# A change to a kernel

A Trainium2 kernel in raw Bass. Each change is traced through the code before it is run; then its result is given, and at the end why.

## The inputs

From the reference program:

~~~python
kernel_name = 'mk_xattn_ffn_d1_seqx_r8_7d802f'
~~~

The reference program's inputs, by name, type and shape:

~~~text
x: float32 [8, 56, 128]
ctx_768: float32 [8, 1500, 96]
L0_xattn_Wq: float32 [128, 512]
L0_xattn_Wk: float32 [96, 512]
L0_xattn_Wv: float32 [96, 512]
L0_xattn_Wout: float32 [512, 128]
L0_xattn_bout: float32 [128]
L0_ffn_clip_x: float32 [1]
L0_ffn_clip_down: float32 [1]
L0_ffn_w_gate: float32 [352, 128]
L0_ffn_w_up: float32 [352, 128]
L0_ffn_w_down: float32 [128, 352]
~~~

## The kernel

This version passes the check below. Parts that the changes do not touch are left out, as marked.

~~~python
import concourse.bass as bass
from concourse import mybir
from contextlib import ExitStack
F32 = mybir.dt.float32
F32R = mybir.dt.float32r
BF16 = mybir.dt.bfloat16
I8 = mybir.dt.int8
ACT = mybir.ActivationFunctionType
ALU = mybir.AluOpType
AX = mybir.AxisListType
B, S, D = 8, 56, 128
M, C = 1500, 96
H, DH = 8, 64
F = 352
KT = 125
T = M // KT
HQ = H * S
G = 4
GQ = HQ // G
MC = 500
NM = M // MC
CHUNKS = G * NM
PAIRS = B // 2
TOK = 2 * S
ALLTOK = B * S
LAG = 3
NATIVE = (5, 11)
SPLIT = tuple(t for t in range(T) if t not in NATIVE)
NS, NN = len(SPLIT), len(NATIVE)
HALF_S = NS // 2
FIRST_CHUNK_PLAN = (0, 1, 1, 1, 1, 1, 1, 2, 2, 2)
FULL_HEADS = 3
HP = H // 2
RING = 4
SCALE = DH ** -0.5
EPS = 1e-5
QMAX = 127.0
HALVES = [slice(0, ALLTOK // 2), slice(ALLTOK // 2, ALLTOK)]
FT = [(0, 128), (128, 128), (256, 96)]
def chunks_at(b, t):
    if t >= T - 2:
        return [(b + 2, t - (T - 2))] if b + 2 < B else []
    if b + 1 >= B:
        return []
    if b == 0:
        return [(1, c) for c in range(sum(FIRST_CHUNK_PLAN[:t]), sum(FIRST_CHUNK_PLAN[:t + 1]))]
    return [(b + 1, t + 2)]
def splits_before(n):
    return NS * (n // T) + sum(t < n % T for t in SPLIT)
def program(nc, x_d, ctxT_d, ctx_d, wqT_d, wkT_d, wvT_d, wout_d, misc_d, wg_d, wu_d, wd_d, out_d):
    stack = ExitStack()
    with stack:
        def sb(name, shape, dt=F32):
            return stack.enter_context(nc.sbuf_tensor(name, shape, dt))
        def ps(name, cols=512, dt=F32):
            return stack.enter_context(nc.psum_tensor(name, [128, cols], dt))
        def sem(name):
            return stack.enter_context(nc.semaphore(name))
        ident = sb("ident", [128, 128])
# ... lines 60 to 63 left out
        wvo = sb("wvo", [C, 2, HP, D])
        misc = sb("misc", [128, D + 2])
        sig127 = sb("sig127", [128, 2])
        ident_sig = [sb(f"ident_sig{k}", [128, 128]) for k in range(2)]
        x_in = sb("x_in", [TOK, PAIRS, D])
        xb = sb("xb", [TOK, PAIRS, D])
# ... lines 70 to 74 left out
        minus_half = sb("minus_half", [TOK, PAIRS])
# ... lines 76 to 78 left out
        x1 = sb("x1", [TOK, PAIRS, D])
        xh = sb("xh", [TOK, PAIRS, D])
        stats2, mv2 = sb("stats2", [TOK, 6]), sb("mv2", [TOK, 2])
        veps2, rstd2, nt2 = sb("veps2", [TOK, 1]), sb("rstd2", [TOK, 1]), sb("nt2", [TOK, 1])
        q_hi = sb("q_hi", [C + 1, B, HQ], F32R)
        q_lo = sb("q_lo", [C, B, HQ], F32R)
        ctxT_in = [sb(f"ctxT_in{p}", [C, M]) for p in range(2)]
        ctxT_hi = [sb(f"ctxT_hi{p}", [C + 1, M], F32R) for p in range(3)]
# ... lines 87 to 97 left out
        inv_t = sb("inv_t", [C, HQ // 32])
        inv = sb("inv", [C, HQ])
        attn = sb("attn", [C, H, 2, S])
        wg, wu = sb("wg", [128, 3, D]), sb("wu", [128, 3, D])
        wd = sb("wd", [D, F])
        wg_q, wu_q = sb("wg_q", [128, 3, D], BF16), sb("wu_q", [128, 3, D], BF16)
        wd_q = sb("wd_q", [D, F], BF16)
# ... lines 105 to 108 left out
        wscale, winv = sb("wscale", [128, 7]), sb("winv", [128, 7])
        xmax = sb("xmax", [TOK, PAIRS])
        xmax1 = sb("xmax1", [TOK, 1])
        xs = sb("xs", [128, 3])
        xscale = sb("xscale", [128, 6])
# ... lines 114 to 128 left out
        p_n = ps("p_n", NM * 512)
        p_s = [p_sw[:, 512 * i:512 * i + 512] for i in range(2)]
        p_mb = [p_m[:, 512 * i:512 * i + 512] for i in range(NM)]
        p_nb = [p_n[:, 512 * i:512 * i + 512] for i in range(NM)]
        p_o, p_x = p_nb[0:2], p_nb[2]
# ... lines 134 to 141 left out
        xh_banks = [p_o[0], p_s[1]]
        y_banks = [p_o[0], p_o[1]]
        names = """
            x0_loaded x_loaded vo_loaded misc_loaded ffn_loaded filler_made warm_made ident_made consts_made ones_made
            ln_step ln0_step pow_made xn_made xnT_made xnT_copied wqk_made wqk_copied wvo_made wvo_copied clip_exp clip_step
            first_q_made first_q_hi_made first_q_full_made ctxT0_hi_made ctxT0_rest_made ctxT1_hi_made first_ctxT_lo_made first_ctx_hi_made
            first_q_lo_made first_chunk_made first_max_made xn0_made shift_made xb_made q_made q_hi_made q_full_made q_lo_made last_q_lo_made row_made ctxT_hi_made ctxT_lo_made ctx_hi_made ctx_lo_made
            max_scored chunk_max_made max_made scored exp_made lo_made pv_done norm_step attn_made last_attn_made
            projected x1_made x1_kept ln2_step veps2_made pow2_made x_centred xh_made
            w_step w_quantised sig_spread wT_made wT_copied
            xhT_made x1T_made x1T_copied xmax3_step xmax_step xmax_spread xscale_made x8_made x_quantised
            gate_made up_made up2_made silu_made h_made last_h_made h_step hmax_ready hmax_spread hs_made
# ... lines 154 to 164 left out
        def key_piece(k):
            return slice(k * MC, (k + 1) * MC)
        def wait_ctxT_hi(eng, b, k):
            if b == 0 and k == 0:
                eng.wait_ge(s.ctxT0_hi_made, 1)
            elif b == 0:
                eng.wait_ge(s.ctxT0_rest_made, k)
            elif b == 1:
                eng.wait_ge(s.ctxT1_hi_made, k + 1)
            else:
                eng.wait_ge(s.ctxT_hi_made, NM * (b - 2) + k + 1)
        def wait_ctxT_lo(eng, b):
            if b == 0:
                eng.wait_ge(s.first_ctxT_lo_made, NM)
            else:
                eng.wait_ge(s.ctxT_lo_made, NM * b)
        def wait_ctxT_in(eng, b):
            if b % 2:
                eng.wait_ge(ctxT_loaded[1], 16 * (b // 2 + 1))
            else:
                eng.wait_ge(ctxT_loaded[0], 16 * (b // 2))
        @block.sync
        def _(sp):
            def load_ctxT(b):
                sp.dma_start(ctxT_in[b % 2][:, :], ctxT_d[b, :, :]).then_inc(ctxT_loaded[b % 2], 16)
            def load_ctx(b):
                sp.dma_start(ctx_in[b % 2][:, :, :].rearrange("k t c -> k (t c)"), ctx_d[b, :, 0:NS * C])\
                    .then_inc(ctx_loaded[b % 2], 16)
            def load_nat(b):
                sp.dma_start(ctx_nat[b % 2][:, :, 0:C],
                             ctx_d[b, :, NS * C:T * C].rearrange("k (t c) -> k t c", c=C)).then_inc(nat_loaded[b % 2], 16)
            def move_max(b, g):
                sp.wait_ge(s.max_made, G * (b - 1) + g + 1)
                sp.dma_start(q_hi[C:C + 1, b, g * GQ:(g + 1) * GQ].bitcast(F32),
                             maxima[b % 2][:, g:g + 1]).then_inc(max_moved[b % 2], 16)
# ... lines 200 to 240 left out
        def _(pool):
# ... lines 242 to 280 left out
            for n in range(T * B):
# ... lines 282 to 305 left out
                if n == T + 11:
                    pool.tensor_copy(ident16[:, :], ident[:, :]).then_inc(s.ident_made, 1)
                    pool.wait_ge(s.ident_made, 3)
                if b % 2 and b >= 3 and t == 1:
                    pool.wait_ge(s.veps2_made, (b - 1) // 2)
                    pool.tensor_tensor(rstd2[:, :], veps2[:, :], minus_half[:, 0:1], ALU.pow)\
                        .then_inc(s.pow2_made, 1)
            pool.wait_ge(s.veps2_made, PAIRS)
            pool.tensor_tensor(rstd2[:, :], veps2[:, :], minus_half[:, 0:1], ALU.pow).then_inc(s.pow2_made, 1)
            pool.wait_ge(s.silu_made, 3)
            pool.wait_ge(s.up2_made, 1)
# ... lines 317 to 319 left out
        def _(act):
# ... lines 321 to 324 left out
            for k in range(2):
# ... lines 326 to 329 left out
                if k == 0:
                    act.wait_ge(s.xnT_made, 1)
                    act.activation(xnT[:, 0:TOK], p_mb[2][:, 0:TOK], ACT.Copy, scale=-0.5).then_inc(s.xnT_copied, 1)
            for g in range(2):
                act.wait_ge(s.first_q_made, g + 1)
                act.activation(q_hi[0:C, 0, g * GQ:(g + 1) * GQ], first_q[g], ACT.Copy).then_inc(s.first_q_hi_made, 1)
            act.wait_ge(s.first_q_made, G)
            act.activation(q_hi[0:C, 0, 2 * GQ:HQ], p_x[0:C, 0:2 * GQ], ACT.Copy).then_inc(s.first_q_hi_made, 2)
            act.activation(e_full[0:C, 0, 2 * GQ:HQ], p_x[0:C, 0:2 * GQ], ACT.Copy).then_inc(s.first_q_full_made, 1)
            for g in range(2):
# ... lines 340 to 347 left out
            def row_copy(k, cols):
                act.wait_ge(s.row_made, k + 1)
                act.activation(q_hi[C:C + 1, 0, cols], row_banks[3 * k][C:C + 1, cols], ACT.Copy)\
                    .then_inc(max_moved[0], 8 * G)
            def split_q(h):
                q_psum = q_banks[h][0:C, S:ALLTOK]
                act.wait_ge(s.q_made, h + 1)
                act.activation(q_hi[0:C, 1:B, h * S:(h + 1) * S], q_psum.rearrange("p (b i) -> p b i", i=S), ACT.Copy)\
                    .then_inc(s.q_hi_made, 1)
                if h < FULL_HEADS:
                    act.activation(q_full[h], q_psum, ACT.Copy).then_inc(s.q_full_made, 1)
            def ctxT1_hi(k):
                if k == 0:
                    wait_ctxT_in(act, 1)
                act.activation(ctxT_hi[1][0:C, key_piece(k)], ctxT_in[1][:, key_piece(k)], ACT.Copy)\
                    .then_inc(s.ctxT1_hi_made, 1)
# ... lines 364 to 370 left out
            def split_ctxT_hi(b, k):
                if k == 0:
                    wait_ctxT_in(act, b)
                    if b >= 3:
                        act.wait_ge(s.scored, T * (b - 2))
                act.activation(ctxT_hi[b % 3][0:C, key_piece(k)], ctxT_in[b % 2][:, key_piece(k)], ACT.Copy)\
                    .then_inc(s.ctxT_hi_made, 1)
            def split_ctx_hi(b, k):
                if k == 0:
                    act.wait_ge(ctx_loaded[b % 2], 16 * (b // 2 + 1))
                    if b >= 2:
                        act.wait_ge(s.pv_done, T * (b - 1))
                tiles = slice(k * HALF_S, (k + 1) * HALF_S)
                act.activation(ctx_hi[b % 2][:, tiles, 0:C], ctx_in[b % 2][:, tiles, :], ACT.Copy)\
                    .then_inc(s.ctx_hi_made, 1)
            for n in range(T * B):
# ... lines 387 to 395 left out
                if b == 1 and t == 2:
                    act.wait_ge(s.misc_loaded, 16)
                    act.activation(sig127[:, :], misc[:, D:D + 2], ACT.Exp, scale=-1.0).then_inc(s.clip_exp, 1)
                act.wait_ge(s.scored, n + 1)
                if n >= RING:
# ... lines 401 to 418 left out
            for k in range(2):
                act.activation(ident_sig[k][:, :], ident[:, :], ACT.Copy, scale=sig127[:, k:k + 1])\
                    .then_inc(s.sig_spread, 1)
            for k, dst in enumerate((wgT[:, :], wuT[:, :], wdT[:, :, :])):
                src = p_mb[k].bitcast(BF16)
                act.wait_ge(s.wT_made, k + 1)
                if k < 2:
                    act.activation(dst, src[:, 0:F], ACT.Copy).then_inc(s.wT_copied, 1)
                else:
                    act.activation(dst[:, 0:2, :], src[:, 0:2 * D].rearrange("p (f n) -> p f n", n=D), ACT.Copy)
                    act.activation(dst[0:96, 2, :], src[0:96, 2 * D:3 * D], ACT.Copy).then_inc(s.wT_copied, 1)
            act.activation(warm[:, :], sig127[0:1, :], ACT.Silu)
            act.wait_ge(s.x1T_made, 1)
            act.activation(x1T[:, :], p_s[0][:, 0:ALLTOK], ACT.Copy).then_inc(s.x1T_copied, 1)
            act.wait_ge(s.xmax_step, 6)
            others = HALVES[1]
            act.activation(x8[:, others], xh_banks[1][:, others], ACT.Copy, scale=xs[:, 2:3]).then_inc(s.x8_made, 1)
            act.wait_ge(s.xscale_made, 1)
            for k, cols in enumerate(HALVES):
                act.wait_ge(s.gate_made, k + 1)
# ... lines 439 to 446 left out
            act.wait_ge(s.gate_made, 4)
            act.activation(silu[:, 1, :], g_banks[1][:, 0:ALLTOK], ACT.Silu, scale=xscale[:, 1:2]).then_inc(s.silu_made, 1)
            act.wait_ge(s.h_made, 4)
            act.wait_ge(s.hs_made, 1)
            act.activation(h8[:, 1, :], hh[:, 1, 0:ALLTOK], ACT.Copy, scale=hs[:, 2:3]).then_inc(s.h8_made, 1)
            act.wait_ge(s.h8_made, 1)
            act.activation(hq[:, 1, :], h8[:, 1, :], ACT.Copy).then_inc(s.h1_quantised, 1)
            act.wait_ge(s.y_step, 3)
            act.dma_start(out_d[:, HALVES[1]], y[:, HALVES[1]]).then_inc(s.out_stored, 16)
        @block.vector
        def _(dve):
# ... lines 458 to 491 left out
            def first_chunk(k):
                dve.wait_ge(s.max_scored, k + 1)
                dve.reduce_max(chunk_max[:, 0, k:k + 1], p_mb[k][0:GQ, 0:MC], AX.X).then_inc(s.first_chunk_made, 1)
# ... lines 495 to 503 left out
            def first_max(g):
                dve.wait_ge(s.max_scored, NM * (g + 1))
                banks = (p_m, p_n)[g % 2][0:GQ, :].rearrange("p (k c) -> p k c", k=NM)
                dve.reduce_max(maxima[0][:, g:g + 1], banks[:, :, 0:MC], AX.XY).then_inc(s.first_max_made, 1)
            def split_q_lo(h):
                dve.wait_ge(s.q_hi_made, h + 1)
                heads_q = slice(h * S, (h + 1) * S)
                dve.tensor_tensor(q_lo[:, 1:B, heads_q],
                                  q_banks[h][0:C, S:ALLTOK].rearrange("p (b i) -> p b i", i=S),
                                  q_hi[0:C, 1:B, heads_q], ALU.subtract).then_inc(s.last_q_lo_made, 1)
            def split_ctxT_lo(b, k):
                wait_ctxT_hi(dve, b, k)
                if k == 0 and b >= 2:
                    dve.wait_ge(s.scored, T * (b - 1))
                dve.tensor_tensor(ctxT_lo[b % 2][:, key_piece(k)], ctxT_in[b % 2][:, key_piece(k)],
                                  ctxT_hi[b % 3][0:C, key_piece(k)], ALU.subtract).then_inc(s.ctxT_lo_made, 1)
            def split_ctx_lo(b, k):
                if b == 0:
                    dve.wait_ge(s.first_ctx_hi_made, 1)
                else:
                    dve.wait_ge(s.ctx_hi_made, 2 * (b - 1) + k + 1)
                if k == 0 and b >= 2:
                    dve.wait_ge(s.pv_done, T * (b - 1))
                tiles = slice(k * HALF_S, (k + 1) * HALF_S)
                dve.tensor_tensor(ctx_lo[b % 2][:, tiles, :], ctx_in[b % 2][:, tiles, :], ctx_hi[b % 2][:, tiles, 0:C],
                                  ALU.subtract).then_inc(s.ctx_lo_made, 1)
            def chunk(b, c):
                dve.wait_ge(s.max_scored, CHUNKS * b + c + 1)
                dve.reduce_max(chunk_max[:, c // NM, c % NM:c % NM + 1], p_mb[c % NM][0:GQ, 0:MC], AX.X)\
                    .then_inc(s.chunk_max_made, 1)
            def group(b, g):
                dve.wait_ge(s.chunk_max_made, CHUNKS * (b - 1) + NM * g + NM)
                dve.reduce_max(maxima[b % 2][:, g:g + 1], chunk_max[:, g, :], AX.X).then_inc(s.max_made, 1)
            for g in range(1, G):
                first_max(g)
            def normalise(b, par, step):
                done = 5 * b
                if step == 0:
                    dve.wait_ge(s.pv_done, T * b + T)
                    dve.transpose(den_t[:, :], p_o[par][C:128, 0:HQ]).then_inc(s.norm_step, 1)
                elif step == 1:
                    dve.wait_ge(s.norm_step, done + 1)
# ... lines 546 to 551 left out
                        .then_inc(s.norm_step, 1)
                else:
                    dve.wait_ge(s.norm_step, done + 5)
                    dve.tensor_tensor(attn[:, :, par, :], p_o[par][0:C, 0:HQ].rearrange("p (h i) -> p h i", i=S),
                                      inv[:, :].rearrange("p (h i) -> p h i", i=S), ALU.mult)\
                        .then_inc(s.attn_made, 1)
            def normalise_last():
                step = norm_half
                n_blocks = HQ // 64
                halves = [(k, slice(k * (HQ // 2), (k + 1) * (HQ // 2)), slice(k * n_blocks, (k + 1) * n_blocks),
                           slice(k * (H // 2), (k + 1) * (H // 2))) for k in range(2)]
                def columns(k, cols, blocks, heads):
                    dve.transpose(den_t[:, cols], p_o[1][C:128, cols]).then_inc(step[k], 1)
                def invert():
                    for k in range(2):
                        dve.wait_ge(step[k], 1)
                    for r in range(0, C, 32):
                        dve.reciprocal(inv_t[r:r + 32, :], den_t[:, :].rearrange("p (k j) -> p k j", j=32)[:, :, 0])\
                            .then_inc(step[0], 1)
                def rows(k, cols, blocks, heads):
                    dve.wait_ge(step[0], 4)
                    dve.transpose(inv[:, cols], inv_t[:, blocks].unsqueeze(2).to_broadcast([C, n_blocks, 32]))\
                        .then_inc(step[k], 1)
                def scale(k, cols, blocks, heads):
                    dve.wait_ge(step[k], 5 - 3 * k)
                    dve.tensor_tensor(attn[:, heads, 1, :], p_o[1][0:C, cols].rearrange("p (h i) -> p h i", i=S),
                                      inv[:, cols].rearrange("p (h i) -> p h i", i=S), ALU.mult)\
                        .then_inc(s.last_attn_made, 1)
                dve.wait_ge(s.pv_done, T * B)
                columns(*halves[0])
                columns(*halves[1])
                invert()
                for half in halves:
                    rows(*half)
                    scale(*half)
            def residual(p, step):
                if step == 0:
                    dve.wait_ge(s.projected, p + 1)
                    if p == 0:
                        dve.wait_ge(s.xb_made, 1)
                    dve.tensor_tensor(x1_now[:, :], p_x[0:TOK, 0:D],
                                      xb[:, p, :], ALU.add)\
                        .then_inc(s.x1_made, 1)
                elif step == 1:
                    dve.wait_ge(s.x1_made, p + 1)
                    dve.bn_stats(stats2[:, :], x1_now[:, :]).then_inc(s.ln2_step, 1)
                elif step == 2:
                    dve.wait_ge(s.ln2_step, 4 * p + 1)
                    dve.tensor_scalar(x1[:, p, :], x1_now[:, :], 1.0, None, ALU.mult).then_inc(s.x1_kept, 1)
                    dve.bn_aggr(mv2[:, :], stats2[:, :]).then_inc(s.ln2_step, 1)
                else:
                    dve.wait_ge(s.ln2_step, 4 * p + 2)
                    dve.tensor_scalar(veps2[:, :], mv2[:, 1:2], EPS, None, ALU.add).then_inc(s.veps2_made, 1)
            def layernorm2(p):
                dve.tensor_scalar(x1_now[:, :], x1_now[:, :], mv2[:, 0:1], None, ALU.subtract)\
                    .then_inc(s.x_centred, 1)
                dve.wait_ge(s.pow2_made, p + 1)
                newton_one(dve, rstd2[:, :], nt2[:, :], veps2[:, :], s.ln2_step, 4 * p + 2)
                dve.wait_ge(s.x_centred, p + 1)
                dve.tensor_scalar(xh[:, p, :], x1_now[:, :], rstd2[:, :], -0.5, ALU.mult, ALU.mult).then_inc(s.xh_made, 1)
            def quantise_weights():
                dve.wait_ge(s.ffn_loaded, 80)
                for k, w in ((0, wg), (3, wu)):
                    dve.reduce_max(wmax[:, k:k + 2], w[:, 0:2, :], AX.X, apply_absolute_value=True)
                    dve.reduce_max(wmax[0:96, k + 2:k + 3], w[0:96, 2, :], AX.X, apply_absolute_value=True)
                dve.reduce_max(wmax[:, 6:7], wd[:, :], AX.X, apply_absolute_value=True).then_inc(s.w_step, 1)
                dve.wait_ge(s.w_step, 2)
                dve.tensor_scalar(wscale[:, :], wmax[:, :], 1.0 / QMAX, None, ALU.mult).then_inc(s.w_step, 1)
                dve.wait_ge(s.w_step, 3)
                dve.reciprocal(winv[:, :], wscale[:, :]).then_inc(s.w_step, 1)
                dve.wait_ge(s.w_step, 4)
                jobs = [(w[0:fn, f, :], q[0:fn, f, :], winv[0:fn, k + f:k + f + 1], slice((k + f) * D, (k + f + 1) * D))
                        for k, w, q in ((0, wg, wg_q), (3, wu, wu_q)) for f, (_, fn) in enumerate(FT)]
                jobs += [(wd[:, :], wd_q[:, :], winv[:, 6:7], slice(6 * D, 6 * D + F))]
                for w, q, r, cols in jobs:
                    dve.tensor_scalar(w8[0:w.shape[0], cols], w, r, None, ALU.mult).then_inc(s.w_step, 1)
                for n, (w, q, r, cols) in enumerate(jobs):
                    dve.wait_ge(s.w_step, 5 + n)
                    dve.tensor_copy(q, w8[0:w.shape[0], cols]).then_inc(s.w_quantised, 1)
            for b in range(B):
# ... lines 632 to 635 left out
                for t in range(T):
# ... lines 637 to 663 left out
                        split_ctx_lo(1, 0)
                    if b == 1 and t == 0:
                        split_ctx_lo(1, 1)
                    if b % 2 == 0 and b and t >= T - 3:
                        for step in ((0,), (1,), (2, 3))[t - (T - 3)]:
                            residual((b - 2) // 2, step)
                    if b % 2 and b >= 3 and t == 9:
                        layernorm2((b - 3) // 2)
                if b == B - 1:
                    quantise_weights()
            dve.reduce_max(xmax[:, 0:3], xh[:, 0:3, :], AX.X, apply_absolute_value=True).then_inc(s.xmax3_step, 1)
            dve.wait_ge(s.xmax3_step, 1)
            dve.reduce_max(xmax[:, 2:3], xmax[:, 0:3], AX.X).then_inc(s.xmax_step, 1)
            normalise_last()
            dve.wait_ge(s.projected, PAIRS)
            dve.bn_stats(stats2[:, :], p_x[0:TOK, 0:D]).then_inc(s.ln2_step, 1)
            dve.wait_ge(s.ln2_step, 4 * PAIRS - 3)
            dve.bn_aggr(mv2[:, :], stats2[:, :]).then_inc(s.ln2_step, 1)
            dve.wait_ge(s.ln2_step, 4 * PAIRS - 2)
            dve.tensor_scalar(veps2[:, :], mv2[:, 1:2], EPS, None, ALU.add).then_inc(s.veps2_made, 1)
            dve.tensor_scalar(x1_now[:, :], p_x[0:TOK, 0:D], mv2[:, 0:1], None, ALU.subtract).then_inc(s.xmax_step, 1)
            dve.wait_ge(s.xmax_step, 2)
            dve.reduce_max(xmax1[:, :], x1_now[:, :], AX.X, apply_absolute_value=True).then_inc(s.xmax_step, 1)
            dve.wait_ge(s.pow2_made, PAIRS)
            newton_one(dve, rstd2[:, :], nt2[:, :], veps2[:, :], s.ln2_step, 4 * (PAIRS - 1) + 2)
            dve.tensor_scalar(xmax[:, 3:4], xmax1[:, :], rstd2[:, :], -0.5, ALU.mult, ALU.mult).then_inc(s.xmax_step, 1)
            dve.tensor_scalar(xh[:, PAIRS - 1, :], x1_now[:, :], rstd2[:, :], -0.5, ALU.mult, ALU.mult)\
                .then_inc(s.xh_made, 1)
            dve.tensor_copy(x1[:, PAIRS - 1, :], p_x[0:TOK, 0:D]).then_inc(s.x1_kept, 1)
            dve.wait_ge(s.xmax_spread, 1)
            dve.reduce_max(xs[:, 1:2], p_mb[0][:, 0:2 * TOK], AX.X).then_inc(s.xmax_step, 1)
            dve.wait_ge(s.xmax_step, 5)
            dve.reciprocal(xs[:, 2:3], xs[:, 1:2]).then_inc(s.xmax_step, 1)
            dve.tensor_scalar(xscale[:, :], wscale[:, 0:6], xs[:, 1:2], None, ALU.mult).then_inc(s.xscale_made, 1)
            own, others = HALVES
            dve.wait_ge(s.xmax_step, 6)
            dve.wait_ge(s.xhT_made, 1)
            dve.tensor_scalar(x8[:, own], xh_banks[0][:, own], xs[:, 2:3], None, ALU.mult).then_inc(s.xmax_step, 1)
            dve.wait_ge(s.xmax_step, 7)
            dve.tensor_copy(xq[:, own], x8[:, own]).then_inc(s.x_quantised, 1)
            dve.wait_ge(s.x8_made, 1)
            dve.tensor_copy(xq[:, others], x8[:, others]).then_inc(s.x_quantised, 1)
            def multiply(f, cols, n_silu, n_up):
                fn = FT[f][1]
                dve.wait_ge(s.up_made, n_up)
                dve.wait_ge(s.silu_made, n_silu)
                dve.scalar_tensor_tensor(hh[0:fn, f, cols], u_banks[f][0:fn, cols], xscale[0:fn, 3 + f:4 + f],
                                         silu[0:fn, f, cols], ALU.mult, ALU.mult).then_inc(s.h_made, 1)
            def largest(k, f):
                fn = FT[f][1]
                dve.reduce_max(hh[0:fn, 1, ALLTOK + k:ALLTOK + k + 1], hh[0:fn, f, 0:ALLTOK], AX.X,
                               apply_absolute_value=True).then_inc(s.h_step, 1)
            multiply(0, own, 1, 1)
            multiply(0, others, 2, 1)
# ... lines 718 to 725 left out
            dve.wait_ge(s.h_step, 2)
            dve.reduce_max(hmax1[:, :], hh[:, 1, :], AX.X, apply_absolute_value=True).then_inc(s.hmax_ready, 1)
            dve.wait_ge(s.hmax_spread, 1)
            dve.reduce_max(hs[:, 1:2], p_o[0][:, 0:128], AX.X).then_inc(s.h_step, 1)
# ... lines 730 to 746 left out
        def _(pe):
            def busy(n, bank):
                for _ in range(n):
                    pe.matmul(bank[:, :], filler[:, :].to_broadcast([128, 128]),
                              filler[:, :].to_broadcast([128, 512]), start=True, stop=True)
# ... lines 752 to 783 left out
            def max_chunk(b, c):
                g, k = c // NM, c % NM
                if g == 0:
                    wait_ctxT_hi(pe, b, k)
                if b == 1 and k == 0:
                    pe.wait_ge(s.q_hi_made, 2 * g + 2)
                if b == 1 and c < 2:
                    pe.wait_ge(s.last_q_lo_made, c + 2)
                done = CHUNKS * (b - 1) + c - NM + 1
                if done > 0:
                    pe.wait_ge(s.chunk_max_made, done)
                pe.matmul(p_mb[k][0:GQ, 0:MC], q_hi[0:C, b, g * GQ:(g + 1) * GQ],
                          ctxT_hi[b % 3][0:C, key_piece(k)], start=True, stop=True).then_inc(s.max_scored, 1)
            def scores(n):
                b, t = divmod(n, T)
                if t == 0:
                    wait_ctxT_lo(pe, b)
                    if b == 0:
                        pe.wait_ge(s.first_q_lo_made, 1)
                        pe.wait_ge(s.q_full_made, FULL_HEADS)
                if n == 1:
                    pe.wait_ge(s.last_q_lo_made, 1)
                if n >= 2:
                    pe.wait_ge(s.exp_made, 2 * (n - 1))
                keys = slice(t * KT, (t + 1) * KT)
                o = p_s[n % 2][0:KT, 0:HQ]
                pe.matmul(o, ctxT_lo[b % 2][:, keys], q_hi[0:C, b, :], start=True, stop=False)
                pe.matmul(o, ctxT_hi[b % 3][0:C, keys], q_lo[:, b, :], start=False, stop=False)
                if t == 0:
                    pe.wait_ge(max_moved[b % 2], 16 * G * (b // 2 + 1))
                pe.matmul(o, ctxT_hi[b % 3][:, keys], q_hi[:, b, :], start=False, stop=True).then_inc(s.scored, 1)
            def weighted(n):
                b, t = divmod(n, T)
                k, o = n % RING, p_o[b % 2]
                if t == 0:
                    if b == 1:
                        pe.wait_ge(s.last_q_lo_made, H - FULL_HEADS)
                    elif b >= 2:
                        pe.wait_ge(s.attn_made, b - 1)
                    if b == 2:
                        pe.wait_ge(s.wvo_copied, 2)
                if t in NATIVE:
                    j = NATIVE.index(t)
                    if j == 0:
                        pe.wait_ge(nat_loaded[b % 2], 16 * (b // 2 + 1))
                    pe.wait_ge(s.exp_made, 2 * n + 2)
                    pe.matmul(o[:, 0:HQ], ctx_nat[b % 2][:, j, :], e_full[:, k, :], start=(t == 0), stop=(t == T - 1),
                              skip_group_check=True).then_inc(s.pv_done, 1)
                    return
                j = SPLIT.index(t)
                if j % HALF_S == 0:
                    pe.wait_ge(s.ctx_lo_made, 2 * b + j // HALF_S + 1)
                pe.wait_ge(s.exp_made, 2 * n + 1)
                pe.matmul(o[:, 0:HQ], ctx_hi[b % 2][:, j, :], e_hi[:, k, :], start=(t == 0), stop=False,
                          skip_group_check=True)
                pe.matmul(o[0:C, 0:HQ], ctx_lo[b % 2][:, j, :], e_hi[:, k, :], start=False, stop=False,
                          skip_group_check=True)
                pe.wait_ge(s.lo_made, splits_before(n) + 1)
                pe.matmul(o[:, 0:HQ], ctx_hi[b % 2][:, j, :], e_lo[:, k, :], start=False, stop=(t == T - 1),
                          skip_group_check=True).then_inc(s.pv_done, 1)
            def project(p):
                pe.wait_ge(s.attn_made, 2 * p + 2)
                for h in range(H):
                    last = pe.matmul(p_x[0:TOK, 0:D], attn[:, h, :, :].rearrange("c b i -> c (b i)"), wvo[:, h % 2, h // 2, :],
                                     start=(h == 0), stop=(h == H - 1))
                last.then_inc(s.projected, 1)
            def project_last(p):
                pe.wait_ge(s.x1_made, p)
                pe.matmul(p_x[0:TOK, 0:D], ident[0:TOK, 0:TOK], xb[:, p, :], start=True, stop=False)
                for h in range(H):
                    pe.wait_ge(s.last_attn_made, 1 + h // 4)
                    last = pe.matmul(p_x[0:TOK, 0:D], attn[:, h, :, :].rearrange("c b i -> c (b i)"), wvo[:, h % 2, h // 2, :],
                                     start=False, stop=(h == H - 1))
                last.then_inc(s.projected, 1)
            def weights_vo():
                pe.wait_ge(s.vo_loaded, 32)
                pe.wait_ge(s.attn_made, 1)
                for j in range(HP):
                    for k, bank in enumerate((p_o[0], p_x)):
                        rows = slice(k * DH, (k + 1) * DH)
                        last = pe.matmul(bank[0:C, j * D:(j + 1) * D], wvT[rows, j, :], wout[rows, j, :],
                                         start=True, stop=True)
                last.then_inc(s.wvo_made, 1)
            def transpose_weights(k):
                o = p_mb[k].bitcast(BF16)
                for f, (f0, fn) in enumerate(FT):
                    if k < 2:
                        last = pe.transpose(o[:, f0:f0 + fn], (wg_q, wu_q)[k][0:fn, f, :], ident16[0:fn, 0:fn])
                    else:
                        last = pe.transpose(o[0:fn, f * D:(f + 1) * D], wd_q[:, f0:f0 + fn], ident16[:, :])
                last.then_inc(s.wT_made, 1)
            def query(h):
                if h < 2:
                    pe.wait_ge(s.first_q_full_made, 3)
                    pe.wait_ge(s.xnT_copied, 2)
                elif h < 4:
                    pe.wait_ge(s.q_full_made, h - 1)
                elif h < 6:
                    pe.wait_ge(s.first_max_made, G - 1)
                else:
                    pe.wait_ge(s.first_max_made, G)
                pe.matmul(q_banks[h][0:C, S:ALLTOK], wqk[:, h % 2, h // 2, :], xnT[:, S:ALLTOK], start=True, stop=True)\
                    .then_inc(s.q_made, 1)
            def row(g):
                return pe.matmul(row_banks[g][C:C + 1, g * GQ:(g + 1) * GQ], maxima[0][:, g:g + 1], ident[0:GQ, 0:GQ],
                                 start=True, stop=True)
# ... lines 890 to 909 left out
            for g in range(G - 1):
                if g == 0:
                    pe.wait_ge(s.first_max_made, G - 1)
                last = row(g)
            last.then_inc(s.row_made, 1)
            query(4)
            pe.wait_ge(s.ones_made, 3)
            pe.wait_ge(s.first_max_made, G)
            row(G - 1).then_inc(s.row_made, 1)
            for n in range(T * B):
# ... lines 920 to 926 left out
                scores(n)
                for nb, c in chunks_at(b, t):
                    max_chunk(nb, c)
                if b % 2 == 0 and b and t == 8:
                    project((b - 2) // 2)
                if b == 0 and t < 3:
                    query(5 + t)
# ... lines 934 to 936 left out
                    weighted(n - LAG)
            for n in range(T * B - LAG, T * B):
                weighted(n)
            pe.wait_ge(s.w_quantised, 7)
            for k in range(3):
                transpose_weights(k)
            pe.wait_ge(s.xh_made, PAIRS - 1)
            pe.wait_ge(s.x1_kept, PAIRS - 1)
            for p in range(PAIRS - 1):
                pe.transpose(xh_banks[p // 2][:, p * TOK:(p + 1) * TOK], xh[:, p, :], ident[0:TOK, 0:TOK])
                pe.transpose(p_s[0][:, p * TOK:(p + 1) * TOK], x1[:, p, :], ident[0:TOK, 0:TOK])
            pe.wait_ge(s.wT_copied, 3)
            pe.wait_ge(s.xmax_step, 1)
            pe.wait_ge(s.sig_spread, 2)
            pe.matmul(p_mb[0][:, 0:TOK], xmax[:, 2:3].to_broadcast([TOK, 128]), ident_sig[0][0:TOK, 0:TOK],
                      start=True, stop=True)
            busy(3, p_mb[1])
            project_last(PAIRS - 1)
            busy(10, p_mb[1])
            pe.wait_ge(s.xmax_step, 4)
            pe.matmul(p_mb[0][:, TOK:2 * TOK], xmax[:, 3:4].to_broadcast([TOK, 128]), ident_sig[0][0:TOK, 0:TOK],
                      start=True, stop=True).then_inc(s.xmax_spread, 1)
            pe.wait_ge(s.xh_made, PAIRS)
            pe.transpose(xh_banks[1][:, (PAIRS - 1) * TOK:PAIRS * TOK], xh[:, PAIRS - 1, :], ident[0:TOK, 0:TOK])\
                .then_inc(s.xhT_made, 1)
            pe.wait_ge(s.x1_kept, PAIRS)
            pe.transpose(p_s[0][:, (PAIRS - 1) * TOK:PAIRS * TOK], x1[:, PAIRS - 1, :], ident[0:TOK, 0:TOK])\
                .then_inc(s.x1T_made, 1)
            busy(6, p_mb[1])
            pe.wait_ge(s.x1T_copied, 1)
            def gate(f):
                f0, fn = FT[f]
                pe.matmul(g_banks[f][0:fn, 0:ALLTOK], wgT[:, f0:f0 + fn], xq[:, :], start=True, stop=True)\
                    .then_inc(s.gate_made, 1)
            def up(f):
                f0, fn = FT[f]
                pe.matmul(u_banks[f][0:fn, 0:ALLTOK], wuT[:, f0:f0 + fn], xq[:, :], start=True, stop=True)\
                    .then_inc(s.up_made, 1)
            for k, cols in enumerate(HALVES):
                pe.wait_ge(s.x_quantised, k + 1)
                pe.matmul(g0_banks[k][:, cols], wgT[:, 0:128], xq[:, cols], start=True, stop=True).then_inc(s.gate_made, 1)
            up(0)
            gate(2)
            for k in (1, 0):
                last = pe.matmul(u2_banks[k][0:96, HALVES[k]], wuT[:, 256:F], xq[:, HALVES[k]], start=True, stop=True)
            last.then_inc(s.up_made, 1)
            gate(1)
            up(1)
# ... lines 985 to 1000 left out
def newton(dve, r, t, v, step, n):
    dve.tensor_tensor(t, r, r, ALU.mult).then_inc(step, 1)
    dve.wait_ge(step, n + 1)
    dve.tensor_tensor(t, t, v, ALU.mult).then_inc(step, 1)
    dve.wait_ge(step, n + 2)
    dve.scalar_tensor_tensor(r, t, 3.0, r, ALU.subtract, ALU.mult).then_inc(step, 1)
    dve.wait_ge(step, n + 3)
def newton_one(dve, r, t, v, step, n):
    dve.scalar_tensor_tensor(t, r, r, v, ALU.mult, ALU.mult).then_inc(step, 1)
    dve.wait_ge(step, n + 1)
    dve.scalar_tensor_tensor(r, t, 3.0, r, ALU.subtract, ALU.mult).then_inc(step, 1)
    dve.wait_ge(step, n + 2)
def kernel(x, ctx_768, L0_xattn_Wq, L0_xattn_Wk, L0_xattn_Wv, L0_xattn_Wout, L0_xattn_bout,
# ... lines 1014 to 1034 left out
    args = [nc.dram_tensor(k, v.shape, mybir.dt.from_np(v.dtype), kind="ExternalInput").ap() for k, v in arrays.items()]
    out = nc.dram_tensor("out_d", (D, ALLTOK), F32, kind="ExternalOutput").ap()
# ... lines 1037 to 1041 left out
~~~

## The check

Each version is built for the chip and then run in the instruction-level simulator with its race detector on. The run must end, and the outputs must be finite and agree with the reference within bounds. A version can fail by a data race, a semaphore race, a deadlock, NaN or inf, wrong values, a read of memory that it has not written, or a refusal by the build. The simulator fills memory that was never written with NaN and refuses most reads of bytes that still belong to an earlier tile.

## Change 1, to the kernel above

~~~diff
--- before.py
+++ after.py
@@ -80,6 +80,9 @@
         xh = sb("xh", [TOK, PAIRS, D])
         stats2, mv2 = sb("stats2", [TOK, 6]), sb("mv2", [TOK, 2])
         veps2, rstd2, nt2 = sb("veps2", [TOK, 1]), sb("rstd2", [TOK, 1]), sb("nt2", [TOK, 1])
+        late_stats, late_mv = sb("late_stats", [TOK, 6]), sb("late_mv", [TOK, 2])
+        late_veps, late_rstd, late_nt = sb("late_veps", [TOK, 1]), sb("late_rstd", [TOK, 1]), sb("late_nt", [TOK, 1])
+        late_x, late_max = sb("late_x", [TOK, D]), sb("late_max", [TOK, 1])
         q_hi = sb("q_hi", [C + 1, B, HQ], F32R)
         q_lo = sb("q_lo", [C, B, HQ], F32R)
         ctxT_in = [sb(f"ctxT_in{p}", [C, M]) for p in range(2)]
@@ -98,6 +101,7 @@
         inv_t = sb("inv_t", [C, HQ // 32])
         inv = sb("inv", [C, HQ])
         attn = sb("attn", [C, H, 2, S])
+        attn_late = sb("attn_late", [C, H, 2, S])
         wg, wu = sb("wg", [128, 3, D]), sb("wu", [128, 3, D])
         wd = sb("wd", [D, F])
         wg_q, wu_q = sb("wg_q", [128, 3, D], BF16), sb("wu_q", [128, 3, D], BF16)
@@ -147,7 +151,7 @@
             first_q_made first_q_hi_made first_q_full_made ctxT0_hi_made ctxT0_rest_made ctxT1_hi_made first_ctxT_lo_made first_ctx_hi_made
             first_q_lo_made first_chunk_made first_max_made xn0_made shift_made xb_made q_made q_hi_made q_full_made q_lo_made last_q_lo_made row_made ctxT_hi_made ctxT_lo_made ctx_hi_made ctx_lo_made
             max_scored chunk_max_made max_made scored exp_made lo_made pv_done norm_step attn_made last_attn_made
-            projected x1_made x1_kept ln2_step veps2_made pow2_made x_centred xh_made
+            projected x1_made x1_kept ln2_step veps2_made pow2_made x_centred xh_made late_projected late_kept late_step late_veps_made late_pow late_xh_made
             w_step w_quantised sig_spread wT_made wT_copied
             xhT_made x1T_made x1T_copied xmax3_step xmax_step xmax_spread xscale_made x8_made x_quantised
             gate_made up_made up2_made silu_made h_made last_h_made h_step hmax_ready hmax_spread hs_made
@@ -306,11 +310,21 @@
                 if n == T + 11:
                     pool.tensor_copy(ident16[:, :], ident[:, :]).then_inc(s.ident_made, 1)
                     pool.wait_ge(s.ident_made, 3)
-                if b % 2 and b >= 3 and t == 1:
+                if b in (3, 5) and t == 1:
                     pool.wait_ge(s.veps2_made, (b - 1) // 2)
                     pool.tensor_tensor(rstd2[:, :], veps2[:, :], minus_half[:, 0:1], ALU.pow)\
                         .then_inc(s.pow2_made, 1)
-            pool.wait_ge(s.veps2_made, PAIRS)
+            pool.wait_ge(s.late_veps_made, 1)
+            pool.tensor_tensor(late_rstd[:, :], late_veps[:, :], minus_half[:, 0:1], ALU.pow).then_inc(s.late_pow, 1)
+            pool.wait_ge(s.late_pow, 1)
+            pool.tensor_tensor(late_nt[:, :], late_rstd[:, :], late_rstd[:, :], ALU.mult).then_inc(s.late_pow, 1)
+            pool.wait_ge(s.late_pow, 2)
+            pool.tensor_scalar(late_nt[:, :], late_nt[:, :], late_veps[:, :], 3.0, ALU.mult, ALU.subtract)\
+                .then_inc(s.late_pow, 1)
+            pool.wait_ge(s.late_pow, 3)
+            pool.tensor_tensor(late_rstd[:, :], late_nt[:, :], late_rstd[:, :], ALU.mult).then_inc(s.late_pow, 1)
+            pool.wait_ge(s.late_pow, 4)
+            pool.wait_ge(s.veps2_made, PAIRS - 1)
             pool.tensor_tensor(rstd2[:, :], veps2[:, :], minus_half[:, 0:1], ALU.pow).then_inc(s.pow2_made, 1)
             pool.wait_ge(s.silu_made, 3)
             pool.wait_ge(s.up2_made, 1)
@@ -427,10 +441,15 @@
                 else:
                     act.activation(dst[:, 0:2, :], src[:, 0:2 * D].rearrange("p (f n) -> p f n", n=D), ACT.Copy)
                     act.activation(dst[0:96, 2, :], src[0:96, 2 * D:3 * D], ACT.Copy).then_inc(s.wT_copied, 1)
+            act.wait_ge(s.late_projected, 1)
+            act.activation(x1[:, PAIRS - 2, :], p_o[0][0:TOK, 0:D], ACT.Copy).then_inc(s.late_kept, 1)
             act.activation(warm[:, :], sig127[0:1, :], ACT.Silu)
+            act.wait_ge(s.late_step, 3)
+            act.wait_ge(s.late_pow, 4)
+            act.activation(xh[:, PAIRS - 2, :], late_x[:, :], ACT.Copy, scale=late_rstd[:, :]).then_inc(s.late_xh_made, 1)
             act.wait_ge(s.x1T_made, 1)
             act.activation(x1T[:, :], p_s[0][:, 0:ALLTOK], ACT.Copy).then_inc(s.x1T_copied, 1)
-            act.wait_ge(s.xmax_step, 6)
+            act.wait_ge(s.xmax_step, 7)
             others = HALVES[1]
             act.activation(x8[:, others], xh_banks[1][:, others], ACT.Copy, scale=xs[:, 2:3]).then_inc(s.x8_made, 1)
             act.wait_ge(s.xscale_made, 1)
@@ -552,7 +571,8 @@
                         .then_inc(s.norm_step, 1)
                 else:
                     dve.wait_ge(s.norm_step, done + 5)
-                    dve.tensor_tensor(attn[:, :, par, :], p_o[par][0:C, 0:HQ].rearrange("p (h i) -> p h i", i=S),
+                    pair = attn_late if b in (4, 5) else attn
+                    dve.tensor_tensor(pair[:, :, par, :], p_o[par][0:C, 0:HQ].rearrange("p (h i) -> p h i", i=S),
                                       inv[:, :].rearrange("p (h i) -> p h i", i=S), ALU.mult)\
                         .then_inc(s.attn_made, 1)
             def normalise_last():
@@ -572,18 +592,23 @@
                     dve.wait_ge(step[0], 4)
                     dve.transpose(inv[:, cols], inv_t[:, blocks].unsqueeze(2).to_broadcast([C, n_blocks, 32]))\
                         .then_inc(step[k], 1)
-                def scale(k, cols, blocks, heads):
-                    dve.wait_ge(step[k], 5 - 3 * k)
-                    dve.tensor_tensor(attn[:, heads, 1, :], p_o[1][0:C, cols].rearrange("p (h i) -> p h i", i=S),
+                def scale(first, n_heads):
+                    cols = slice(first * S, (first + n_heads) * S)
+                    dve.tensor_tensor(attn[:, first:first + n_heads, 1, :],
+                                      p_o[1][0:C, cols].rearrange("p (h i) -> p h i", i=S),
                                       inv[:, cols].rearrange("p (h i) -> p h i", i=S), ALU.mult)\
                         .then_inc(s.last_attn_made, 1)
                 dve.wait_ge(s.pv_done, T * B)
                 columns(*halves[0])
                 columns(*halves[1])
                 invert()
-                for half in halves:
-                    rows(*half)
-                    scale(*half)
+                rows(*halves[0])
+                dve.wait_ge(step[0], 5)
+                scale(0, 2)
+                scale(2, 2)
+                rows(*halves[1])
+                dve.wait_ge(step[1], 2)
+                scale(4, 4)
             def residual(p, step):
                 if step == 0:
                     dve.wait_ge(s.projected, p + 1)
@@ -664,43 +689,65 @@
                         split_ctx_lo(1, 0)
                     if b == 1 and t == 0:
                         split_ctx_lo(1, 1)
-                    if b % 2 == 0 and b and t >= T - 3:
+                    if b in (2, 4) and t >= T - 3:
                         for step in ((0,), (1,), (2, 3))[t - (T - 3)]:
                             residual((b - 2) // 2, step)
-                    if b % 2 and b >= 3 and t == 9:
+                    if b in (3, 5) and t == 9:
                         layernorm2((b - 3) // 2)
                 if b == B - 1:
                     quantise_weights()
-            dve.reduce_max(xmax[:, 0:3], xh[:, 0:3, :], AX.X, apply_absolute_value=True).then_inc(s.xmax3_step, 1)
+            dve.reduce_max(xmax[:, 0:2], xh[:, 0:2, :], AX.X, apply_absolute_value=True).then_inc(s.xmax3_step, 1)
             dve.wait_ge(s.xmax3_step, 1)
-            dve.reduce_max(xmax[:, 2:3], xmax[:, 0:3], AX.X).then_inc(s.xmax_step, 1)
+            dve.reduce_max(xmax[:, 2:3], xmax[:, 0:2], AX.X).then_inc(s.xmax_step, 1)
             normalise_last()
-            dve.wait_ge(s.projected, PAIRS)
+            late = PAIRS - 2
+            dve.wait_ge(s.late_kept, 1)
+            dve.bn_stats(late_stats[:, :], x1[:, late, :]).then_inc(s.late_step, 1)
+            dve.wait_ge(s.late_step, 1)
+            dve.bn_aggr(late_mv[:, :], late_stats[:, :]).then_inc(s.late_step, 1)
+            dve.wait_ge(s.late_step, 2)
+            dve.tensor_scalar(late_veps[:, :], late_mv[:, 1:2], EPS, None, ALU.add).then_inc(s.late_veps_made, 1)
+            dve.tensor_scalar(late_x[:, :], x1[:, late, :], late_mv[:, 0:1], -0.5, ALU.subtract, ALU.mult)\
+                .then_inc(s.late_step, 1)
+            dve.wait_ge(s.late_step, 3)
+            dve.reduce_max(late_max[:, :], late_x[:, :], AX.X, apply_absolute_value=True).then_inc(s.late_step, 1)
+            dve.wait_ge(s.late_step, 4)
+            dve.tensor_scalar(late_max[:, :], late_max[:, :], -1.0, None, ALU.mult).then_inc(s.late_step, 1)
+            dve.wait_ge(s.projected, PAIRS - 1)
             dve.bn_stats(stats2[:, :], p_x[0:TOK, 0:D]).then_inc(s.ln2_step, 1)
-            dve.wait_ge(s.ln2_step, 4 * PAIRS - 3)
+            dve.wait_ge(s.ln2_step, 4 * PAIRS - 7)
             dve.bn_aggr(mv2[:, :], stats2[:, :]).then_inc(s.ln2_step, 1)
-            dve.wait_ge(s.ln2_step, 4 * PAIRS - 2)
+            dve.wait_ge(s.ln2_step, 4 * PAIRS - 6)
             dve.tensor_scalar(veps2[:, :], mv2[:, 1:2], EPS, None, ALU.add).then_inc(s.veps2_made, 1)
             dve.tensor_scalar(x1_now[:, :], p_x[0:TOK, 0:D], mv2[:, 0:1], None, ALU.subtract).then_inc(s.xmax_step, 1)
             dve.wait_ge(s.xmax_step, 2)
             dve.reduce_max(xmax1[:, :], x1_now[:, :], AX.X, apply_absolute_value=True).then_inc(s.xmax_step, 1)
-            dve.wait_ge(s.pow2_made, PAIRS)
-            newton_one(dve, rstd2[:, :], nt2[:, :], veps2[:, :], s.ln2_step, 4 * (PAIRS - 1) + 2)
-            dve.tensor_scalar(xmax[:, 3:4], xmax1[:, :], rstd2[:, :], -0.5, ALU.mult, ALU.mult).then_inc(s.xmax_step, 1)
+            dve.wait_ge(s.xmax_step, 3)
+            dve.tensor_scalar(xmax1[:, :], xmax1[:, :], -0.5, None, ALU.mult).then_inc(s.xmax_step, 1)
+            dve.wait_ge(s.late_pow, 4)
+            dve.wait_ge(s.late_step, 5)
+            dve.scalar_tensor_tensor(xmax[:, 2:3], late_max[:, :], late_rstd[:, :], xmax[:, 2:3], ALU.mult, ALU.max)\
+                .then_inc(s.late_step, 1)
+            dve.wait_ge(s.pow2_made, PAIRS - 1)
+            newton_one(dve, rstd2[:, :], nt2[:, :], veps2[:, :], s.ln2_step, 4 * (PAIRS - 2) + 2)
+            dve.wait_ge(s.xmax_step, 4)
+            dve.wait_ge(s.late_step, 6)
+            dve.scalar_tensor_tensor(xmax[:, 3:4], xmax1[:, :], rstd2[:, :], xmax[:, 2:3], ALU.mult, ALU.max)\
+                .then_inc(s.xmax_step, 1)
             dve.tensor_scalar(xh[:, PAIRS - 1, :], x1_now[:, :], rstd2[:, :], -0.5, ALU.mult, ALU.mult)\
                 .then_inc(s.xh_made, 1)
             dve.tensor_copy(x1[:, PAIRS - 1, :], p_x[0:TOK, 0:D]).then_inc(s.x1_kept, 1)
             dve.wait_ge(s.xmax_spread, 1)
-            dve.reduce_max(xs[:, 1:2], p_mb[0][:, 0:2 * TOK], AX.X).then_inc(s.xmax_step, 1)
-            dve.wait_ge(s.xmax_step, 5)
+            dve.reduce_max(xs[:, 1:2], p_mb[0][:, 0:TOK], AX.X).then_inc(s.xmax_step, 1)
+            dve.wait_ge(s.xmax_step, 6)
             dve.reciprocal(xs[:, 2:3], xs[:, 1:2]).then_inc(s.xmax_step, 1)
-            dve.tensor_scalar(xscale[:, :], wscale[:, 0:6], xs[:, 1:2], None, ALU.mult).then_inc(s.xscale_made, 1)
             own, others = HALVES
-            dve.wait_ge(s.xmax_step, 6)
+            dve.wait_ge(s.xmax_step, 7)
             dve.wait_ge(s.xhT_made, 1)
             dve.tensor_scalar(x8[:, own], xh_banks[0][:, own], xs[:, 2:3], None, ALU.mult).then_inc(s.xmax_step, 1)
-            dve.wait_ge(s.xmax_step, 7)
+            dve.wait_ge(s.xmax_step, 8)
             dve.tensor_copy(xq[:, own], x8[:, own]).then_inc(s.x_quantised, 1)
+            dve.tensor_scalar(xscale[:, :], wscale[:, 0:6], xs[:, 1:2], None, ALU.mult).then_inc(s.xscale_made, 1)
             dve.wait_ge(s.x8_made, 1)
             dve.tensor_copy(xq[:, others], x8[:, others]).then_inc(s.x_quantised, 1)
             def multiply(f, cols, n_silu, n_up):
@@ -847,11 +894,18 @@
                     last = pe.matmul(p_x[0:TOK, 0:D], attn[:, h, :, :].rearrange("c b i -> c (b i)"), wvo[:, h % 2, h // 2, :],
                                      start=(h == 0), stop=(h == H - 1))
                 last.then_inc(s.projected, 1)
+            def project_late(p):
+                pe.wait_ge(s.attn_made, B - 1)
+                pe.matmul(p_o[0][0:TOK, 0:D], ident[0:TOK, 0:TOK], xb[:, p, :], start=True, stop=False)
+                for h in range(H):
+                    last = pe.matmul(p_o[0][0:TOK, 0:D], attn_late[:, h, :, :].rearrange("c b i -> c (b i)"),
+                                     wvo[:, h % 2, h // 2, :], start=False, stop=(h == H - 1))
+                last.then_inc(s.late_projected, 1)
             def project_last(p):
-                pe.wait_ge(s.x1_made, p)
+                pe.wait_ge(s.x1_made, PAIRS - 2)
                 pe.matmul(p_x[0:TOK, 0:D], ident[0:TOK, 0:TOK], xb[:, p, :], start=True, stop=False)
                 for h in range(H):
-                    pe.wait_ge(s.last_attn_made, 1 + h // 4)
+                    pe.wait_ge(s.last_attn_made, min(1 + h // 2, 3))
                     last = pe.matmul(p_x[0:TOK, 0:D], attn[:, h, :, :].rearrange("c b i -> c (b i)"), wvo[:, h % 2, h // 2, :],
                                      start=False, stop=(h == H - 1))
                 last.then_inc(s.projected, 1)
@@ -927,7 +981,7 @@
                 scores(n)
                 for nb, c in chunks_at(b, t):
                     max_chunk(nb, c)
-                if b % 2 == 0 and b and t == 8:
+                if b in (2, 4) and t == 8:
                     project((b - 2) // 2)
                 if b == 0 and t < 3:
                     query(5 + t)
@@ -937,29 +991,34 @@
                     weighted(n - LAG)
             for n in range(T * B - LAG, T * B):
                 weighted(n)
+            project_late(PAIRS - 2)
             pe.wait_ge(s.w_quantised, 7)
             for k in range(3):
                 transpose_weights(k)
-            pe.wait_ge(s.xh_made, PAIRS - 1)
-            pe.wait_ge(s.x1_kept, PAIRS - 1)
-            for p in range(PAIRS - 1):
+            pe.wait_ge(s.xh_made, PAIRS - 2)
+            pe.wait_ge(s.x1_kept, PAIRS - 2)
+            for p in range(PAIRS - 2):
                 pe.transpose(xh_banks[p // 2][:, p * TOK:(p + 1) * TOK], xh[:, p, :], ident[0:TOK, 0:TOK])
                 pe.transpose(p_s[0][:, p * TOK:(p + 1) * TOK], x1[:, p, :], ident[0:TOK, 0:TOK])
             pe.wait_ge(s.wT_copied, 3)
-            pe.wait_ge(s.xmax_step, 1)
             pe.wait_ge(s.sig_spread, 2)
-            pe.matmul(p_mb[0][:, 0:TOK], xmax[:, 2:3].to_broadcast([TOK, 128]), ident_sig[0][0:TOK, 0:TOK],
-                      start=True, stop=True)
+            busy(1, p_mb[1])
             busy(3, p_mb[1])
             project_last(PAIRS - 1)
-            busy(10, p_mb[1])
-            pe.wait_ge(s.xmax_step, 4)
-            pe.matmul(p_mb[0][:, TOK:2 * TOK], xmax[:, 3:4].to_broadcast([TOK, 128]), ident_sig[0][0:TOK, 0:TOK],
+            busy(4, p_mb[1])
+            p = PAIRS - 2
+            pe.wait_ge(s.late_kept, 1)
+            pe.transpose(p_s[0][:, p * TOK:(p + 1) * TOK], x1[:, p, :], ident[0:TOK, 0:TOK])
+            pe.wait_ge(s.late_xh_made, 1)
+            pe.transpose(xh_banks[1][:, p * TOK:(p + 1) * TOK], xh[:, p, :], ident[0:TOK, 0:TOK])
+            busy(2, p_mb[1])
+            pe.wait_ge(s.xmax_step, 5)
+            pe.matmul(p_mb[0][:, 0:TOK], xmax[:, 3:4].to_broadcast([TOK, 128]), ident_sig[0][0:TOK, 0:TOK],
                       start=True, stop=True).then_inc(s.xmax_spread, 1)
-            pe.wait_ge(s.xh_made, PAIRS)
+            pe.wait_ge(s.xh_made, PAIRS - 1)
             pe.transpose(xh_banks[1][:, (PAIRS - 1) * TOK:PAIRS * TOK], xh[:, PAIRS - 1, :], ident[0:TOK, 0:TOK])\
                 .then_inc(s.xhT_made, 1)
-            pe.wait_ge(s.x1_kept, PAIRS)
+            pe.wait_ge(s.x1_kept, PAIRS - 1)
             pe.transpose(p_s[0][:, (PAIRS - 1) * TOK:PAIRS * TOK], x1[:, PAIRS - 1, :], ident[0:TOK, 0:TOK])\
                 .then_inc(s.x1T_made, 1)
             busy(6, p_mb[1])
~~~

### Trace

1. The diff, hunk by hunk.
 - New SBUF: `late_stats`, `late_mv`, `late_veps`, `late_rstd`, `late_nt`, `late_x`, `late_max`, `attn_late`. Six new semaphores.
 - Pool: `pow2_made` at b 3 and 5 only, then a late pow and Newton chain, then the last pow.
 - ACT: reads `p_o[0]` into `x1[:, 2, :]`, writes `xh[:, 2, :]`; `xmax_step` wait 6 becomes 7.
 - DVE: batches 4 and 5 go to `attn_late`; `scale` in three pieces; the residual and layernorm of pair 2 leave the loop; late statistics added; `xmax` folded; counts renumbered; `xscale` moved.
 - PE: `project_late` into `p_o[0]`; `project_last` waits changed; transposes of pairs 0 and 1 first, pair 2 later; one maximum matmul.

2. Loop counts after removing pair 2. `residual` runs at b=2 and b=4, for p=0 and 1. Each pair gives `ln2_step` two increments there and two in `newton_one`, so 8 at the loop's end. The tail `bn_stats` makes 9, and the wait is 4*4-7 = 9. `bn_aggr` makes 10, and the wait is 10. `newton_one` has n = 4*2+2 = 10 and waits 11 and 12. `veps2_made` reaches 2 in the loop and 3 in the tail, where the Pool waits for 3. `pow2_made` reaches 2 from b=3 and b=5, then 3, which the DVE awaits. These agree.

3. `xmax_step`: the reduce over `xmax[:, 0:2]` gives 1, the centring 2, `xmax1` 3, its multiplication by -0.5 4, the fold into `xmax[:, 3:4]` 5, `xs` 6, the reciprocal 7, `x8` 8. The waits are 2, 3, 4, PE 5, DVE 6, 7, 8 and ACT 7. All are met by the intended producer. `late_step` runs 1 to 6: stats, aggr, centre, max, negate, fold. Its waits of 1 to 6 match, with ACT at 3.

4. Signs. The Pool computes (r²v - 3)r, about -2/sigma. `late_x` is -0.5(x - mean), so their product is +(x - mean)/sigma. `late_max` is 0.5|x - mean| negated, times -2/sigma, which is positive before `ALU.max`. For the last pair, `xmax1` times -0.5 times the negative `rstd2` is positive as well. The values hold. Every operand of the Pool chain is in SBUF, so the PSUM ban on the Pool is not touched.

5. Could the new waits form a cycle? PE issues `project_late` before the weight transposes. ACT copies three weight transposes, then waits `late_projected`, already on its way. DVE waits `late_kept` only after `normalise_last`, which needs only `pv_done`. The Pool's `late_veps_made` comes from the DVE before the DVE waits `late_pow`. PE's wait on `late_xh_made` needs `late_step` 3 and `late_pow` 4, neither of which needs a later PE instruction. No cycle appears.

6. `attn_late`: `pair = attn_late if b in (4, 5) else attn` writes par 0 at b=4 and par 1 at b=5. `project_late` waits `attn_made` 7, the increment of b=6, behind both writes and behind the read of `p_o[0]` by b=6. Batch 6 then writes `attn` par 0. Its last reader is `project(1)` at n=56, before the matmul that gives `pv_done` 84; the TensorE section of the Trainium skill states that matmuls complete in program order. `xb` is covered because the DVE waited `xb_made` at b=2, before `attn_made` 7.

7. `last_attn_made`: three `scale` calls give 1, 2, 3 for heads 0-1, 2-3, 4-7. `min(1 + h // 2, 3)` gives 1,1,2,2,3,3,3,3. It matches. `step[0]` is 1+3+1 = 5 and `step[1]` is 1+1 = 2, as waited. `project_last` overwrites `p_x` after `x1_made` 2, the last DVE read of `p_x` by `residual(1)`.

8. Now the lifetime of the late projection. The writer is `pe.matmul(p_o[0][0:TOK, 0:D], ...)`, on partitions 0-111, columns 0-127 of the first bank of `p_n`. The reader is ACT: `act.wait_ge(s.late_projected, 1)` then `act.activation(x1[:, PAIRS - 2, :], p_o[0][0:TOK, 0:D], ACT.Copy).then_inc(s.late_kept, 1)`. Which instruction writes `p_o[0]` next, and does it wait `late_kept`?
 The alias line is printed: `xh_banks = [p_o[0], p_s[1]]`. After `project_late`, PE does:
 - `pe.wait_ge(s.w_quantised, 7)` and the three weight transposes into `p_mb`;
 - `pe.wait_ge(s.xh_made, PAIRS - 2)`, which is 2, and `pe.wait_ge(s.x1_kept, PAIRS - 2)`, which is 2;
 - for p=0, `pe.transpose(xh_banks[p // 2][:, p * TOK:(p + 1) * TOK], ...)`. Index 0//2 = 0 is `p_o[0]`, columns 0-111, all 128 partitions.
 - for p=1, index 1//2 = 0 again, columns 112-223.
 Together they cover all 128 columns that ACT must read.

9. Do the two waits cover the ACT read indirectly? `xh_made` 2 comes from `layernorm2(1)` at b=5, t=9. `x1_kept` 2 comes from `residual(1)` at b=4. Both precede batch 7 and say nothing of ACT. `w_quantised` 7 comes from `quantise_weights` on the DVE, which waits on nothing from the ACT copy. `pe.wait_ge(s.wT_copied, 3)` stands after the loop, and in ACT's order its third increment comes before the late copy anyway. The first `pe.wait_ge(s.late_kept, 1)` comes after `project_last` and `busy(4, ...)`, guarding only the transpose of `x1`. No edge therefore runs from the ACT read to the PE write.

10. Which comes first in time? ACT reaches the late copy only after waiting `wT_made` 3 and running the two activations of the third weight copy. PE has nothing outstanding between its `wT_made` 3 and the p=0 transpose, since the two waits were met batches ago. The transpose will normally overwrite or overlap the bank before ACT reads it. The PSUM page of the Trainium skill also calls a TensorE write beside a ScalarE read of one bank and quadrant a collision. Besides the race, `x1[:, 2, :]` would receive transposed `xh` data.

11. The remaining places. Pair 2 is later transposed into `p_s[1]` columns 224-335 and `p_s[0]`, after `late_xh_made` and `late_kept`; pair 3 takes 336-447. `p_mb[0]` is rewritten after `wT_copied` 3. The move of `xscale` keeps its ordering on `xs` through `xmax_step` 6. No second fault shows. The left-out parts of `normalise` do not bear on step 8.

12. Weighing: counts, signs and waits elsewhere close. The bank shared by `project_late` and `xh_banks[0]` has an unordered ACT read and PE write on every schedule. Wrong values would follow, but the race detector should report this pair first. The forecast is a data race on `p_o[0]`.

Verdict before the run: it fails with a data race (chance of passing: 4 in 100).

### Result

The version failed with a data race.

~~~text
PsumBankConflict: PSUM bank conflict (core 0): Activation READ(p_n) and the earlier PE WRITE(p_n) both use PSUM bank 5, partitions 0-31, and nothing orders them: the earlier instruction is PE instruction #728 and engine Activation is only synchronized with PE instructions through #725.
Prior Instruction I-2750 :  PE Matmult out=[dt.float32@p_n_set+112:[[1536, 128], [1, 112]]] in=[dt.float32@ident_set:[[128, 112], [1, 112]], dt.float32@xh_set+128:[[512, 112], [1, 128]]] start_tensor_calc=True stop_tensor_calc=True is_transpose=True tile_size=(128, 128) tile_position=(0, 0) 
Current Instruction I-893 : ACT Activation wait:S[late_projected]>=1 out=[dt.float32@x1_set+256:[[512, 112], [1, 128]]] in=[dt.float32@p_n_set:[[1536, 112], [1, 128]], 0, 1, 0] func=ActivationFunctionType.Copy  update:S[late_kept]++1
~~~

## Trying a fix

Steps 8 and 9 found it. The earlier write, #728, is the p=1 transpose (`p_n_set+112`); the current I-893 is the ACT read awaiting `late_projected`, ordered only through PE #725. PE must await `late_kept` before its first `xh_banks[0]` transpose; the present wait comes too late.

~~~diff
--- before.py
+++ after.py
@@ -998,4 +998,5 @@
             pe.wait_ge(s.xh_made, PAIRS - 2)
             pe.wait_ge(s.x1_kept, PAIRS - 2)
+            pe.wait_ge(s.late_kept, 1)
             for p in range(PAIRS - 2):
                 pe.transpose(xh_banks[p // 2][:, p * TOK:(p + 1) * TOK], xh[:, p, :], ident[0:TOK, 0:TOK])
~~~

Both transposes into `p_o[0]` now follow the ACT copy that raises `late_kept`. No cycle appears: that copy needs `late_projected` and the three weight transposes, all issued earlier on PE. No count changes and no space is taken; the later wait on the same count stays harmless. The remaining risk is a second fault in the renumbered tail or in the left-out lines, though the printed waits and increments agree. Chance of passing: 88 in 100.

The patched version passed the check.

The patched version passed in the simulator, and was not run on a chip. The run bears out the missing order and shows no second fault in the tail. The patch cures the fault, and the rest of the change stands. It also puts the transposes of pairs 0 and 1 behind ACT's weight copies, which stand before the late copy in ACT's order. Moving their loop below the later `pe.wait_ge(s.late_kept, 1)` would also place them after the late copy (not run).

## Why change 1 failed

An ACT read and a later PE write of one PSUM bank and quadrant must be ordered by a wait that cannot pass before the read has completed, directly or through a chain of waits. The message reports that nothing orders this pair, and a second name for the bank does not lift the rule.

In the kernel before the change, the printed ACT code reads nothing from `p_o[0]` between the batch loop and these transposes, and pair 2 was projected into `p_x`.

A chip is exposed too: the PSUM page of the Trainium skill says that a TensorE write beside a ScalarE read of one bank and quadrant raises `PSUM_COLLISION`. Even without overlap in time, an earlier transpose destroys the projection.

The trace in hindsight. Step 8 decided it by following the `xh_banks` alias to `p_o[0]`, and step 9 by showing that no wait before the transposes covers the ACT read. Both rest on printed lines. Recounted, `ln2_step` 9 to 12, `xmax_step` 1 to 8, `late_step` 1 to 6 and `last_attn_made` 1 to 3 agree with the code. The patched version keeps the lines of steps 2 to 7 and 11, and its pass supports them in the simulator only. The wrong values forecast in steps 10 and 12 were not run.

To carry over. When a change puts a new result into a PSUM bank that also has another name, list every later write through each alias and find, before the first one, a wait that cannot pass until the new reader has completed, whether it is direct or reached through other waits.
